# A change to a kernel

A Trainium2 kernel in raw Bass. Each change is traced through the code before it is run; then its result is given, and at the end why.

## The inputs

The reference program's inputs, by name, type and shape:

~~~text
x: float32 [2, 512, 128]
ctx_768: float32 [2, 154, 96]
g_xattn: float32 [1]
g_ffn: float32 [1]
L0_xattn_Wq: float32 [128, 128]
L0_xattn_bq: float32 [128]
L0_xattn_Wk: float32 [96, 128]
L0_xattn_bk: float32 [128]
L0_xattn_Wv: float32 [96, 128]
L0_xattn_bv: float32 [128]
L0_xattn_Wo: float32 [128, 128]
L0_xattn_bo: float32 [128]
L0_ffn_gate_w: float32 [128, 8]
L0_ffn_w1: float32 [8, 128, 512]
L0_ffn_b1: float32 [8, 512]
L0_ffn_w2: float32 [8, 512, 128]
L0_ffn_b2: float32 [8, 128]
~~~

## The kernel

This version passes the check below. Parts that the changes do not touch are left out, as marked.

~~~python
from contextlib import ExitStack
import concourse.bass as bass
from concourse import mybir
F32 = mybir.dt.float32
BF16 = mybir.dt.bfloat16
I32 = mybir.dt.int32
ALU = mybir.AluOpType
ACT = mybir.ActivationFunctionType
AX = mybir.AxisListType
P = 128
NB, NQ, C = 2, 512, 128
NK, CK = 154, 96
H, D = 16, 8
T = NB * NQ // P
TB = NQ // P
KL = NK - P
G, J = 4, 4
PR = H // 2
NBLK = T + 7
ROW = 2 * C + 4
STK = 96
NC = 6
QPART = (0, 0, 0, 1, 1, 2)
KPART = (0, 1, 2, 0, 1, 0)
KW = NB * C + NB * C // 2
U, UT = 4, 2
UQ = UT * P
E, FF = 8, 512
FC = FF // P
SCALE = float(D) ** -0.5
EPS = 1e-5
def plan():
    steps = [("ctxT", 0, 0), ("xT", 0, 0), ("k", 0, 0), ("q", 0, 0), ("kT", 0, 0), ("kLT", 0, 0), ("qT", 0, 0)]
    first = [("max", 0, k) for k in range(5 * UT)]
    steps += first[:2] + [("xT", 1, 0)] + first[2:4] + [("q", 1, 0)] + first[4:7] + [("v", 0, 0), ("qT", 1, 0)]
    steps += first[7:] + [("kT", 1, 0), ("shift", 0, 0)]
    late, slot = {}, 0
    for u in range(U):
        nxt = [("max", u + 1, k) for k in range(5 * UT)] if u + 1 < U else []
        if u == 0:
            nxt.insert(2, ("q", 2, 0))
        if u == 1:
            nxt.insert(2, ("q", 3, 0))
        for g in range(G):
            steps.append(("score", u, g))
            take = 4
            steps += nxt[:take]
            nxt = nxt[take:]
            steps += late.pop(slot, [])
            for wait, step in ((1, ("pv", u, g)), (2, ("turn", u, g))):
                late.setdefault(slot + wait, []).append(step)
            if g == G - 1:
                for wait, kind in ((3, "back"), (4, "out"), (5, "normedT"), (6, "route")):
                    late.setdefault(slot + wait, []).append((kind, u, 0))
            slot += 1
            if g == G - 2 and u + 1 < U:
                steps.append(("shift", u + 1, 0))
        if u + 2 < U:
            steps.append(("qT", u + 2, 0))
    for n in sorted(late):
        steps += late[n]
    return steps
WIDE = ("ctxT", "xT", "kT", "qT", "shift")
RING = ("k", "q", "kLT", "v", "max", "turn", "back", "out", "normedT", "route")
class Wide:
    def __init__(self, place, before):
        self.place, self.before, self.turn = place, before, None
def fillings(steps):
    last, count, open_, of = [0, 0], 0, None, {}
    held = [0, 0]
    def new():
        place = min((n for n in range(2) if open_ is None or n != open_[0].place), key=lambda n: held[n])
        return Wide(place, last[place])
    for s in steps:
        if s[0] in WIDE:
            w = new()
            count += 1
            w.turn = count
            last[w.place] = held[w.place] = count
            of[s] = [w]
        elif s[0] == "score":
            of[s] = []
            for _ in range(5):
                if open_ is None:
                    open_ = [new(), 0]
                    held[open_[0].place] = 10 ** 6
                of[s].append((open_[0], open_[1]))
                open_[1] += 1
                if open_[1] == 4:
                    count += 1
                    open_[0].turn = count
                    last[open_[0].place] = held[open_[0].place] = count
                    open_ = None
    assert open_ is None
    return of
def program(nc, a, out):
    ctx = ExitStack()
    with ctx:
        def sb(name, shape, dt=F32):
            return ctx.enter_context(nc.sbuf_tensor(name, shape, dt))
        def sem(name):
            return ctx.enter_context(nc.semaphore(name))
# ... lines 103 to 114 left out
        idf = sb("ident_f", [P, P]); idb = sb("ident_b", [P, P], BF16)
# ... lines 116 to 121 left out
        qT = sb("q_stack_T", [P, PR, T * P], BF16)
        k = sb("k_f", [P, KW]); kr = sb("k_rest", [P, KW]); kp = sb("k_parts", [P, 3, KW], BF16)
        kl = sb("k_left_f", [P, NB, C])
        ks = sb("k_stack", [P, NB * PR, 2, P], BF16)
        ksL = sb("k_left_stack", [P, NB * G, P], BF16)
        kT = sb("k_stack_T", [P, NB, H, P], BF16)
        kLT = sb("k_left_stack_T", [P, NB, G, P], BF16)
# ... lines 129 to 132 left out
        NPT = 6
        pt = sb("probs_T", [P, NPT, 4, UQ])
        oT = sb("o_T", [P, 2, UQ])
# ... lines 136 to 139 left out
        rows = nc.dram_tensor("rows", (T * P, ROW), F32, kind="Internal").ap()
# ... lines 141 to 155 left out
        olo = sb("slot_one_hot", [P, T, P], BF16); rhs = sb("block_one_hot", [P, T, 3, NBLK], BF16)
        inv = sb("slot_tokens", [P, 3, NBLK]); gi = sb("gather_index", [P, NBLK], I32)
# ... lines 158 to 161 left out
        NX = 4
        xg = sb("gathered", [P, NX, ROW]); xgT = sb("gathered_T", [P, 2, P]);
        old = qs[:].rearrange("p t r c m -> p (t r c m)").bitcast(F32)
        w1c, hb, hT = (old[:, 2 * FF * n:2 * FF * (n + 1)].rearrange("p (s f) -> p s f", s=2) for n in range(3))
        yo = old[:, 6 * FF:7 * FF].rearrange("p (s f) -> p s f", s=4)
        yb = old[:, 7 * FF:7 * FF + 2 * C].rearrange("p (s f) -> p s f", s=2)
        ring = [ctx.enter_context(nc.psum_tensor(f"ring{i}", [P, 512], F32)) for i in range(2)]
        pa = [ctx.enter_context(nc.psum_tensor(f"wide{i}", [P, 1024], F32)) for i in range(2)]
        po = [ctx.enter_context(nc.psum_tensor(f"pv{i}", [P, 512], F32)) for i in range(2)]
        wk_in = sem("wk_in"); wv_in = sem("wv_in"); bk_in = sem("bk_in"); bq_in = sem("bq_in"); bv_in = sem("bv_in")
        bo_in = sem("bo_in"); act_warm = sem("act_warm"); wide_full = sem("wide_full"); wide_free = sem("wide_free")
        cleared_cx = sem("cleared_cx"); cleared_half = sem("cleared_half"); cleared_ksL = sem("cleared_ksL")
        cleared_ks = sem("cleared_ks"); cleared_qs = sem("cleared_qs");
        cleared_v = sem("cleared_v"); cleared_ms = sem("cleared_ms"); cleared_row = sem("cleared_row")
        qs_base = sem("qs_base"); qs_equal = sem("qs_equal"); kparts_ready = sem("kparts_ready")
        ksL_ready = sem("ksL_ready"); ones_ready = sem("ones_ready")
        x_in = [sem(f"x_in{i}") for i in range(2)]
# ... lines 179 to 185 left out
        xT_ps = sem("xT_ps"); xT_ready = sem("xT_ready"); q_ps = sem("q_ps"); q_read = sem("q_read")
        qbase = sem("q_base"); qs_ready = sem("qs_ready"); qsT_ps = sem("qsT_ps"); qT_ready = sem("qT_ready")
        cT_ps = sem("cT_ps"); cT_ready = sem("cT_ready"); kv_ps = sem("kv_ps"); kv_read = sem("kv_read")
        v_ready = sem("v_ready"); ks_ready = sem("ks_ready"); ksT_ps = sem("ksT_ps"); kT_ready = sem("kT_ready")
        ring_full = sem("ring_full"); ring_free = sem("ring_free")
        score_full = sem("score_full"); probs_ready = sem("probs_ready")
        shift_ready = sem("shift_ready"); mT_ready = sem("mT_ready")
# ... lines 193 to 202 left out
        xgT_ps = sem("xgT_ps"); xgT_ready = sem("xgT_ready"); w1c_ready = sem("w1c_ready")
        h_ps = sem("h_ps"); hb_ready = sem("hb_ready"); hidden_ready = sem("hidden_ready")
        scattered = [sem(f"scattered{i}") for i in range(4)]; y_ps = sem("y_ps"); y_read = sem("y_read"); yo_ready = sem("yo_ready")
        steps = plan()
        ringed = [s for s in steps if s[0] in RING]
        fills = fillings(steps)
        exps = {}
        for s in steps:
            if s[0] == "score":
                for w, quarter in fills[s]:
                    if quarter == 3:
                        exps[w] = len(exps)
        turn_of = {n: w.turn for w, n in exps.items()}
        at_ring = {s: n for n, s in enumerate(ringed)}
        freed = [sum(x[0] != "out" for x in ringed[:n + 1]) for n in range(len(ringed))]
        units = [(u, g) for u in range(U) for g in range(G)]
        def wide_of(u, g):
            return turn_of[(5 * (G * u + g) + 4) // 4]
        block = ctx.enter_context(nc.Block())
        @block.sync
        def _(sp):
            xv = a["x"].rearrange("b (t p) c -> p (b t) c", p=P)
            sp.dma_start(x[:, 0:TB, :], xv[:, 0:TB, :]).then_inc(x_in[0], 16)
            sp.dma_start(wk[:], a["L0_xattn_Wk"]).then_inc(wk_in, 16)
            sp.dma_start(wq[:], a["L0_xattn_Wq"]).then_inc(wq_in, 16)
            sp.dma_start(bias[:, 1, :], a["L0_xattn_bk"].partition_broadcast(P)).then_inc(bk_in, 16)
            sp.dma_start(bias[:, 0, :], a["L0_xattn_bq"].partition_broadcast(P)).then_inc(bq_in, 16)
            sp.dma_start(x[:, TB:T, :], xv[:, TB:T, :]).then_inc(x_in[1], 16)
            sp.dma_start(wv[:], a["L0_xattn_Wv"]).then_inc(wv_in, 16)
            sp.dma_start(bias[:, 2, :], a["L0_xattn_bv"].partition_broadcast(P)).then_inc(bv_in, 16)
            sp.dma_start(gates[:, 0:1], a["g_xattn"].partition_broadcast(P)).then_inc(gates_in, 16)
            sp.dma_start(gates[:, 1:2], a["g_ffn"].partition_broadcast(P)).then_inc(gates_in, 16)
            sp.dma_start(bias[:, 3, :], a["L0_xattn_bo"].partition_broadcast(P)).then_inc(bo_in, 16)
            sp.dma_start(wo[:], a["L0_xattn_Wo"]).then_inc(wo_in, 16)
            sp.dma_start(gw[:], a["L0_ffn_gate_w"]).then_inc(gw_in, 16)
            sp.dma_start(b1r[:], a["L0_ffn_b1"].rearrange("e (c p) -> (e c) p", p=P)).then_inc(b1_in, 16)
            sp.dma_start(b2[:], a["L0_ffn_b2"].partition_broadcast(P)).then_inc(b2_in, 16)
            w1v = a["L0_ffn_w1"].rearrange("e d f -> d e f")
            w2v = a["L0_ffn_w2"].rearrange("e (c p) n -> p e c n", p=P)
            for h in range(2):
                es = slice(h * E // 2, (h + 1) * E // 2)
                sp.dma_start(w1[:, es, :], w1v[:, es, :]).then_inc(w1_in, 16)
                for e in range(h * E // 2, (h + 1) * E // 2):
                    sp.dma_start(w2[:, e], w2v[:, e]).then_inc(w2_in, 16)
            rv = rows.rearrange("(t p) c -> p t c", p=P)
            for u in range(U):
                sp.wait_ge(weight_ready, u + 1)
                sp.dma_start(rv[:, UT * u:UT * u + UT, :], row[:, UT * u:UT * u + UT, :]).then_inc(rows_out, 16)
        @block.scalar
        def _(act):
# ... lines 253 to 259 left out
            for s in steps:
# ... lines 261 to 280 left out
                elif kind == "qT":
                    src = bank[0:STK].bitcast(BF16).rearrange("p (t r q) -> p r t q", t=UT, r=PR)
                    o = qT[0:STK, :, UQ * u:UQ * u + UQ].rearrange("p r (t q) -> p r t q", t=UT)
                    for t in range(UT):
                        last = nc.scalar.activation(o[:, :, t, :], src[:, :, t, :], ACT.Copy)
                    last.then_inc(wide_free, 1)
                elif kind == "shift":
                    src = bank[STK:P, 0:UQ // 2].bitcast(BF16).unsqueeze(1).to_broadcast([P - STK, PR, UQ])
                    nc.scalar.activation(qT[STK:P, :, UQ * u:UQ * u + UQ], src, ACT.Copy).then_inc(wide_free, 1)
                elif kind == "q":
                    for c in (1, 2, 4):
                        act.wait_ge(qs_base, 3 * u + (1 if c < 4 else 2))
                        o = qs[:, UT * u:UT * u + UT].rearrange("p t r c m -> p (t r) c m")
                        nc.scalar.activation(o[:, :, c, :], o[:, :, 0 if c < 4 else 3, :], ACT.Copy).then_inc(qs_equal, 1)
                elif kind == "score":
                    for w, quarter in fills[s]:
                        if quarter != 3:
                            continue
                        act.wait_ge(wide_full, w.turn)
                        done = exps[w]
                        if done >= NPT:
                            act.wait_ge(pv_full, (4 * (done - NPT) + 3) // 5 + 1)
                        nc.scalar.activation(pt[:, done % NPT].rearrange("p c q -> p (c q)"), pa[w.place][:],
                                             ACT.Exp, scale=SCALE).then_inc(wide_free, 1)
# ... lines 305 to 308 left out
                elif kind == "pv":
                    act.wait_ge(pv_full, pvs + 1)
                    if pvs >= 2:
                        act.wait_ge(ring_full, at_ring[("turn", (pvs - 2) // G, (pvs - 2) % G)] + 1)
                    nc.scalar.activation(oT[:, pvs % 2, :], po[pvs % 2][:, 0:UQ], ACT.Copy).then_inc(oT_ready, 1)
                    pvs += 1
                if s == ("q", 1, 0):
                    act.wait_ge(gates_in, 32)
                    nc.scalar.activation(tg[:], gates[:], ACT.Tanh).then_inc(gates_ready, 1)
            act.wait_ge(act_warm, 1)
            nc.scalar.activation(warm[:, 1:2], warm[:, 0:1], ACT.Gelu).then_inc(act_warm, 1)
            for i in range(NBLK):
                act.wait_ge(xgT_ps, i + 1)
                if i >= 2:
                    act.wait_ge(h_ps, i - 1)
                nc.scalar.activation(xgT[:, i % 2], po[i % 2][:, 0:P], ACT.Copy).then_inc(xgT_ready, 1)
                act.wait_ge(hb_ready, i + 1)
                if i >= 2:
                    act.wait_ge(y_ps, i - 1)
                nc.scalar.activation(hT[:, i % 2], hb[:, i % 2], ACT.Gelu).then_inc(hidden_ready, 1)
        @block.gpsimd
        def _(pool):
# ... lines 331 to 353 left out
            def inverse_std(b):
                ts = slice(b * TB, (b + 1) * TB)
                pool.wait_ge(aggr, TB * (b + 1))
                nc.gpsimd.tensor_scalar(ve[:, ts], mv[:, ts, 1], EPS, None, ALU.add).then_inc(pl, 1)
                pool.wait_ge(pl, b + 1)
                pool.wait_ge(cleared_half, 1)
                nc.gpsimd.tensor_tensor(rstd[:, ts], ve[:, ts], mhalf[:, ts], ALU.pow).then_inc(rstd_ready, 1)
            inverse_std(0)
            nc.gpsimd.memset(qs[:, 0:UT, :, NC:, :], 0.0).then_inc(cleared_qs, 1)
            inverse_std(1)
            for u in range(1, U):
                nc.gpsimd.memset(qs[:, UT * u:UT * u + UT, :, NC:, :], 0.0).then_inc(cleared_qs, 1)
            nc.gpsimd.memset(v[:].rearrange("p b h m -> p (b h m)"), 0.0).then_inc(cleared_v, 1)
            nc.gpsimd.memset(vL[:].rearrange("p b g j m -> p (b g j m)"), 0.0).then_inc(cleared_v, 1)
            nc.gpsimd.memset(ms[:].rearrange("p t m -> p (t m)").bitcast(F32), 0.0).then_inc(cleared_ms, 1)
            nc.gpsimd.memset(row[:, :, 2 * C:], 0.0).then_inc(cleared_row, 1)
            pool.wait_ge(gates_ready, 1)
            pool.wait_ge(bo_in, 16)
# ... lines 372 to 399 left out
            AHEAD = 3
# ... lines 401 to 416 left out
        def _(dve):
            chain = [0]
            def link(ins):
                chain[0] += 1
                ins.then_inc(dv, 1)
                dve.wait_ge(dv, chain[0])
            def statistics(b):
                dve.wait_ge(x_in[b], 16)
                for t in range(b * TB, (b + 1) * TB):
                    last = nc.vector.bn_stats(st[:, t, :], x[:, t, :])
                link(last)
                for t in range(b * TB, (b + 1) * TB):
                    nc.vector.bn_aggr(mv[:, t, :], st[:, t, :]).then_inc(aggr, 1)
            def normalise(b):
                dve.wait_ge(rstd_ready, b + 1)
                for t in range(b * TB, (b + 1) * TB):
                    nc.vector.tensor_scalar(xn[:, t, :], x[:, t, :], mv[:, t, 0:1], rstd[:, t:t + 1],
                                            ALU.subtract, ALU.mult).then_inc(xn_ready, 1)
            nc.vector.memset(ks[:].rearrange("p n a m -> p (n a m)").bitcast(F32), 0.0).then_inc(cleared_ks, 1)
            statistics(0)
            normalise(0)
            for s in steps:
                kind, u, n = s
                if s not in at_ring:
                    continue
                r = at_ring[s]
                bank = ring[r % 2]
                if kind == "k":
                    dve.wait_ge(bk_in, 16)
                    dve.wait_ge(mask_step, 3)
# ... lines 447 to 456 left out
                    link(nc.vector.tensor_tensor(k[:, NB * C:].rearrange("p (n m) -> p n m", m=2 * D),
                                                 klj[:, :, 0:2].rearrange("p n j m -> p n (j m)"),
                                                 klj[:, :, 2:4].rearrange("p n j m -> p n (j m)"), ALU.add))
                    link(nc.vector.tensor_copy(kp[:, 0], k[:]))
                    link(nc.vector.tensor_tensor(kr[:], k[:], kp[:, 0], ALU.subtract))
                    link(nc.vector.tensor_copy(kp[:, 1], kr[:]))
                    nc.vector.tensor_tensor(kp[:, 2], kr[:], kp[:, 1], ALU.subtract).then_inc(kparts_ready, 1)
                    dve.wait_ge(kparts_ready, 1)
                    dve.wait_ge(cleared_ks, 1)
                    for c in range(NC):
                        both = ks[:, :, :, 16 * c:16 * c + 16]
                        for par in range(2):
                            src = kp[:, KPART[c], 0:NB * C].rearrange("p (n m) -> p n m", m=16)[:, :, 8 * par:8 * par + 8]
                            nc.vector.tensor_copy(both[:, :, par, 8 * par:8 * par + 8], src).then_inc(ks_ready, 1)
                    for part in range(2):
                        at = STK + H * part
                        o = ks[:].rearrange("p (b r) a m -> p b (r a m)", b=NB)[:, :, at:at + (P + 1) * (H - 1) + 1:P + 1]
                        nc.vector.memset(o, 1.0).then_inc(ks_ready, 1)
                    dve.wait_ge(cleared_ksL, 1)
                    for c in range(NC):
                        nc.vector.tensor_copy(ksL[:, :, 16 * c:16 * c + 16],
                                              kp[:, KPART[c], NB * C:].rearrange("p (n m) -> p n m", m=16)
                                              ).then_inc(ksL_ready, 1)
                elif kind == "q":
                    if u == 0:
                        dve.wait_ge(bq_in, 16)
# ... lines 483 to 569 left out
                elif kind == "route":
# ... lines 571 to 588 left out
                    link(nc.vector.reciprocal(lr[:, ts], ls[:, ts]))
                    dve.wait_ge(cleared_row, 1)
                    nc.vector.tensor_scalar(row[:, ts, 2 * C], lr[:, ts], tg[:, 1:2], None, ALU.mult).then_inc(weight_ready, 1)
            dve.wait_ge(rank_ps, 1)
            cnt = po[0][:, T * E:T * E + E]
            dve.wait_ge(oh_ready, U)
            link(nc.vector.tensor_tensor(nbk[:], cnt.unsqueeze(2).to_broadcast([P, E, T]),
                                         hi128[:, 0:T].unsqueeze(1).to_broadcast([P, E, T]), ALU.is_gt))
            link(nc.vector.tensor_reduce(nb[:], nbk[:], AX.X, ALU.add))
            link(nc.vector.tensor_tensor_scan(end[:], one8[:], nb[:], 0.0, ALU.mult, ALU.add))
            link(nc.vector.tensor_tensor(base[:], end[:], nb[:], ALU.subtract))
            link(nc.vector.scalar_tensor_tensor(sl[:], base[:].unsqueeze(1).to_broadcast([P, T, E]), float(P),
                                                po[0][:, 0:T * E].rearrange("p (t e) -> p t e", e=E), ALU.mult, ALU.add))
            link(nc.vector.tensor_tensor(sl[:], sl[:], oh[:], ALU.mult))
            link(nc.vector.tensor_reduce(slot[:], sl[:], AX.X, ALU.add))
            link(nc.vector.tensor_tensor(ge[:], slot[:].unsqueeze(2).to_broadcast([P, T, NBLK + 1]),
# ... lines 605 to 616 left out
            link(nc.vector.tensor_reduce(bef[:], bge[:], AX.X, ALU.add))
            nc.vector.tensor_scalar(be[:], bef[:], float(E - 1), None, ALU.min).then_inc(expert_ready, 1)
            dve.wait_ge(inv_ps, 1)
            link(nc.vector.tensor_copy(inv[:], po[1][:, 0:3 * NBLK].rearrange("p (a i) -> p a i", a=3)))
            link(nc.vector.scalar_tensor_tensor(tokf[:], inv[:, 2], float(P), inv[:, 1], ALU.mult, ALU.add))
            nc.vector.tensor_copy(gi[:], tokf[:]).then_inc(index_ready, 1)
            link(nc.vector.scalar_tensor_tensor(sif[:], inv[:, 0], -float(2 * T * P), tokf[:], ALU.mult, ALU.add))
            nc.vector.tensor_scalar(si[:], sif[:], float(2 * T * P), None, ALU.add).then_inc(index_ready, 1)
            dve.wait_ge(b1_ps, 1)
            nc.vector.tensor_copy(b1[:], ring[0][:, 0:E * FC]).then_inc(b1_ready, 1)
# ... lines 627 to 631 left out
            def weights(i):
                ex[i] = nc.vector.value_load(be[0:1, i:i + 1], min_val=0, max_val=E - 1)
                if i >= 2:
                    dve.wait_ge(h_ps, i - 1)
                src = w1[:].rearrange("d e f -> d (e f)")[:, bass.ds(ex[i] * FF, FF)]
                nc.vector.tensor_copy(w1c[:, i % 2, :], src).then_inc(w1c_ready, 1)
            def finish(i):
                dve.wait_ge(y_ps, i + 1)
                bsl = b2[:].rearrange("p e c -> p (e c)")[:, bass.ds(ex[i] * C, C)]
                nc.vector.tensor_tensor(yb[:, i % 2, :], ring[i % 2][:, 0:C], bsl, ALU.add).then_inc(y_read, 1)
                dve.wait_ge(y_read, i + 1)
                if i >= 4:
                    dve.wait_ge(scattered[i % 4], 16 * (i // 4))
                g = xg[:, i % NX, :]
                nc.vector.scalar_tensor_tensor(yo[:, i % 4, :], yb[:, i % 2, :], g[:, 2 * C:2 * C + 1], g[:, C:2 * C],
                                               ALU.mult, ALU.add).then_inc(yo_ready, 1)
# ... lines 648 to 661 left out
        def _(pe):
            pe.wait_ge(ident, 2)
            pvs = 0
            for s in steps:
                kind, u, n = s
                b = u * UT // TB
                uq = slice(UQ * u, UQ * u + UQ)
                if s in at_ring:
                    r = at_ring[s]
                    bank = ring[r % 2]
                    if r >= 2:
                        before = ringed[r - 2]
                        if before[0] == "out":
                            pe.wait_ge(x2_ready, before[1] + 1)
                        else:
                            pe.wait_ge(ring_free, freed[r - 2])
                if kind in WIDE:
                    w = fills[s][0]
                    wide = pa[w.place]
# ... lines 681 to 709 left out
                                                xnT[:, (UT * u + t) * P:(UT * u + t + 1) * P], wq[:], start=True, stop=True)
                    last.then_inc(ring_full, 1)
                elif kind == "kT":
                    pe.wait_ge(ks_ready, 2 * NC + 2)
                    for h in range(H):
                        last = nc.tensor.transpose(wide[:, 64 * h:64 * h + 64].bitcast(BF16), ks[:, u * PR + h // 2, h % 2, :],
                                                   idb[:])
                    last.then_inc(wide_full, 1)
                elif kind == "kLT":
                    pe.wait_ge(ksL_ready, NC)
# ... lines 720 to 748 left out
                elif kind == "shift":
                    pe.wait_ge(shift_ready, u + 1)
                    for t in range(UT):
                        last = nc.tensor.transpose(wide[:, 64 * t:64 * t + 64].bitcast(BF16), ms[:, UT * u + t, :], idb[:])
                    last.then_inc(wide_full, 1)
                elif kind == "score":
                    if n == 0:
                        pe.wait_ge(wide_free, fills[("shift", u, 0)][0].turn)
                    for c, (w, quarter) in enumerate(fills[s]):
                        if quarter == 0 and w.before:
                            pe.wait_ge(wide_free, w.before)
                        o = pa[w.place][:, UQ * quarter:UQ * quarter + UQ]
                        if c < J:
                            h = J * n + c
                            last = nc.tensor.matmul(o, kT[:, b, h, :], qT[:, h // 2, uq], start=True, stop=True)
                        else:
                            for half in range(2):
                                last = nc.tensor.matmul(o[64 * half:64 * half + 64, :],
                                                        kLT[:, b, n, 64 * half:64 * half + 64],
                                                        qT[:, 2 * n + half, uq], start=True, stop=True)
                        if quarter == 3:
                            last.then_inc(wide_full, 1)
                elif kind == "pv":
                    pe.wait_ge(wide_free, wide_of(u, n))
                    pe.wait_ge(v_ready, 3 + 2 * J)
                    if pvs >= 2:
                        pe.wait_ge(oT_ready, pvs - 1)
                    c0 = 5 * (G * u + n)
                    pieces = [pt[:, ((c0 + c) // 4) % NPT, (c0 + c) % 4, :] for c in range(5)]
                    o = po[pvs % 2]
                    nc.tensor.matmul(o[:, 0:UQ], vL[:, b, n].rearrange("p j m -> p (j m)"), pieces[4],
                                     start=True, stop=False, skip_group_check=True)
                    for j in range(J):
# ... lines 782 to 807 left out
                elif kind == "route":
# ... lines 809 to 813 left out
                    last.then_inc(ring_full, 1)
            pe.wait_ge(oT_ready, U * G)
            pe.wait_ge(consts2, 6)
            pe.wait_ge(oh_ready, U)
            flat = oh[:].rearrange("p t e -> p (t e)")
            nc.tensor.matmul(po[0][:, 0:T * E], tri[:], flat, start=True, stop=False, skip_group_check=True)
            for d in range(1, T):
                nc.tensor.matmul(po[0][:, d * E:T * E], ones[:], flat[:, 0:(T - d) * E], start=False, stop=True,
                                 skip_group_check=True)
            for t in range(T):
                last = nc.tensor.matmul(po[0][:, T * E:T * E + E], ones[:], flat[:, t * E:(t + 1) * E], start=False, stop=True,
                                        skip_group_check=True)
            last.then_inc(rank_ps, 1)
            pe.wait_ge(b1_in, 16)
            pe.wait_ge(ring_free, freed[-1])
            nc.tensor.transpose(ring[0][:, 0:E * FC], b1r[:], idf[0:E * FC, 0:E * FC]).then_inc(b1_ps, 1)
            pe.wait_ge(olo_ready, T + 2)
            for t in range(T):
                last = nc.tensor.matmul(po[1][:, 0:3 * NBLK], olo[:, t, :], rhs[:, t].rearrange("p a i -> p (a i)"),
                                        start=(t == 0), stop=(t == T - 1))
            last.then_inc(inv_ps, 1)
            pe.wait_ge(index_ready, 1)
# ... lines 836 to 838 left out
            def turn_rows(i):
                pe.wait_ge(gathered[i % NX], 16 * (i // NX + 1))
                if i >= 2:
                    pe.wait_ge(xgT_ready, i - 1)
                nc.tensor.transpose(po[i % 2][:, 0:P], xg[:, i % NX, 0:C], idf[:]).then_inc(xgT_ps, 1)
            def first_half(i):
                pe.wait_ge(xgT_ready, i + 1)
                pe.wait_ge(w1c_ready, i + 1)
                if i >= 2:
                    pe.wait_ge(hb_ready, i - 1)
                for c in range(FC):
                    last = nc.tensor.matmul(pa[i % 2][:, c * P:(c + 1) * P], w1c[:, i % 2, c * P:(c + 1) * P], xgT[:, i % 2],
                                            start=True, stop=True)
                last.then_inc(h_ps, 1)
# ... lines 853 to 856 left out
            for i in range(NBLK):
# ... lines 858 to 863 left out
                if i >= 2:
                    pe.wait_ge(y_read, i - 1)
                for c in range(FC):
                    last = nc.tensor.matmul(ring[i % 2][:, 0:C], hT[:, i % 2, c * P:(c + 1) * P],
                                            w2f[:, bass.ds(e * (FC * C) + c * C, C)], start=(c == 0), stop=(c == FC - 1))
                last.then_inc(y_ps, 1)
NAMES = ["x", "ctx_768", "g_xattn", "g_ffn", "L0_xattn_Wq", "L0_xattn_bq", "L0_xattn_Wk", "L0_xattn_bk",
         "L0_xattn_Wv", "L0_xattn_bv", "L0_xattn_Wo", "L0_xattn_bo", "L0_ffn_gate_w", "L0_ffn_w1",
         "L0_ffn_b1", "L0_ffn_w2", "L0_ffn_b2"]
def kernel(**inputs):
# ... lines 874 to 878 left out
    for name in NAMES:
        arr = np.ascontiguousarray(inputs[name])
        arrays[f"in_{name}"] = arr
        a[name] = nc.dram_tensor(f"in_{name}", arr.shape, mybir.dt.from_np(arr.dtype), kind="ExternalInput").ap()
    out = nc.dram_tensor("out_x", (NB, NQ, C), F32, kind="ExternalOutput").ap()
# ... lines 884 to 887 left out
~~~

## The check

Each version is built for the chip and then run in the instruction-level simulator with its race detector on. The run must end, and the outputs must be finite and agree with the reference within bounds. A version can fail by a data race, a semaphore race, a deadlock, NaN or inf, wrong values, a read of memory that it has not written, or a refusal by the build. The simulator fills memory that was never written with NaN and refuses most reads of bytes that still belong to an earlier tile. The race detector takes semaphore waits and drains, with what follows from them, as order. Queue order serves between TensorE's matmuls and transposes, except in the row-tile case below; on another engine it does not order a compute instruction's write after an earlier compute instruction's read, whatever the distance. It also counts as data races, when nothing orders them, two engines on one PSUM bank and 32-partition quadrant, reads included; two matmuls from different row tiles of one tiling mode into one bank and quadrant; and two Pool instructions in which different Q7 cores both read or both write the same 16 partitions, the cores being counted from each operand's start partition. A wait on an engine's compute instruction covers its earlier compute instructions. Most reads of SBUF or PSUM bytes last written under another tensor's name are refused, padding included.

## Change 1, to the kernel above

~~~diff
--- before.py
+++ after.py
@@ -16,6 +16,7 @@
 KL = NK - P
 G, J = 4, 4
 PR = H // 2
+RB = 3
 NBLK = T + 7
 ROW = 2 * C + 4
 STK = 96
@@ -25,41 +26,45 @@
 KW = NB * C + NB * C // 2
 U, UT = 4, 2
 UQ = UT * P
+CH = 5 * G
 E, FF = 8, 512
 FC = FF // P
 SCALE = float(D) ** -0.5
 EPS = 1e-5
 def plan():
-    steps = [("ctxT", 0, 0), ("xT", 0, 0), ("k", 0, 0), ("q", 0, 0), ("kT", 0, 0), ("kLT", 0, 0), ("qT", 0, 0)]
+    steps = [("ctxT", 0, 0), ("xT", 0, 0), ("k", 0, 0), ("q", 0, 0), ("kT", 0, 0), ("qT", 0, 0), ("kLT", 0, 0)]
     first = [("max", 0, k) for k in range(5 * UT)]
-    steps += first[:2] + [("xT", 1, 0)] + first[2:4] + [("q", 1, 0)] + first[4:7] + [("v", 0, 0), ("qT", 1, 0)]
-    steps += first[7:] + [("kT", 1, 0), ("shift", 0, 0)]
-    late, slot = {}, 0
+    steps += first[:4] + [("xT", 1, 0)] + first[4:] + [("q", 1, 0), ("shift", 0, 0), ("v", 0, 0), ("qT", 1, 0)]
+    at = {}
+    def put(when, *step):
+        at.setdefault(when, []).append(step)
     for u in range(U):
-        nxt = [("max", u + 1, k) for k in range(5 * UT)] if u + 1 < U else []
+        t0 = CH * u
+        if u + 1 < U:
+            for k in range(5 * UT):
+                put(t0 + PLAN["max0"] + k * PLAN["maxn"] // 8, "max", u + 1, k)
+            put(t0 + PLAN["shift"], "shift", u + 1, 0)
+        if u + 2 < U:
+            put(t0 + PLAN["q"], "q", u + 2, 0)
+            put(t0 + PLAN["qT"], "qT", u + 2, 0)
         if u == 0:
-            nxt.insert(2, ("q", 2, 0))
-        if u == 1:
-            nxt.insert(2, ("q", 3, 0))
+            put(t0 + PLAN["kT"], "kT", 1, 0)
         for g in range(G):
-            steps.append(("score", u, g))
-            take = 4
-            steps += nxt[:take]
-            nxt = nxt[take:]
-            steps += late.pop(slot, [])
-            for wait, step in ((1, ("pv", u, g)), (2, ("turn", u, g))):
-                late.setdefault(slot + wait, []).append(step)
-            if g == G - 1:
-                for wait, kind in ((3, "back"), (4, "out"), (5, "normedT"), (6, "route")):
-                    late.setdefault(slot + wait, []).append((kind, u, 0))
-            slot += 1
-            if g == G - 2 and u + 1 < U:
-                steps.append(("shift", u + 1, 0))
-        if u + 2 < U:
-            steps.append(("qT", u + 2, 0))
-    for n in sorted(late):
-        steps += late[n]
+            full = 4 * ((5 * g + 4) // 4) + 3
+            when = t0 + full + PLAN["pv"]
+            put(when, "pv", u, g)
+            put(when + PLAN["turn"], "turn", u, g)
+        when += PLAN["turn"]
+        for kind in ("back", "out", "normedT", "route"):
+            when += PLAN[kind]
+            put(when, kind, u, 0)
+    for n in range(max(at) + 1):
+        if n < U * CH:
+            steps.append(("score", n // CH, n % CH))
+        steps += at.get(n, [])
     return steps
+PLAN = {"max0": 1, "maxn": 12, "shift": 16, "q": 2, "qT": 8, "kT": 5, "pv": 3, "turn": 3, "back": 3, "out": 2,
+        "normedT": 5, "route": 2}
 WIDE = ("ctxT", "xT", "kT", "qT", "shift")
 RING = ("k", "q", "kLT", "v", "max", "turn", "back", "out", "normedT", "route")
 class Wide:
@@ -79,18 +84,16 @@
             last[w.place] = held[w.place] = count
             of[s] = [w]
         elif s[0] == "score":
-            of[s] = []
-            for _ in range(5):
-                if open_ is None:
-                    open_ = [new(), 0]
-                    held[open_[0].place] = 10 ** 6
-                of[s].append((open_[0], open_[1]))
-                open_[1] += 1
-                if open_[1] == 4:
-                    count += 1
-                    open_[0].turn = count
-                    last[open_[0].place] = held[open_[0].place] = count
-                    open_ = None
+            if open_ is None:
+                open_ = [new(), 0]
+                held[open_[0].place] = 10 ** 6
+            of[s] = [(open_[0], open_[1])]
+            open_[1] += 1
+            if open_[1] == 4:
+                count += 1
+                open_[0].turn = count
+                last[open_[0].place] = held[open_[0].place] = count
+                open_ = None
     assert open_ is None
     return of
 def program(nc, a, out):
@@ -165,14 +168,15 @@
         w1c, hb, hT = (old[:, 2 * FF * n:2 * FF * (n + 1)].rearrange("p (s f) -> p s f", s=2) for n in range(3))
         yo = old[:, 6 * FF:7 * FF].rearrange("p (s f) -> p s f", s=4)
         yb = old[:, 7 * FF:7 * FF + 2 * C].rearrange("p (s f) -> p s f", s=2)
-        ring = [ctx.enter_context(nc.psum_tensor(f"ring{i}", [P, 512], F32)) for i in range(2)]
+        ring = [ctx.enter_context(nc.psum_tensor(f"ring{i}", [P, 512], F32)) for i in range(RB)]
         pa = [ctx.enter_context(nc.psum_tensor(f"wide{i}", [P, 1024], F32)) for i in range(2)]
-        po = [ctx.enter_context(nc.psum_tensor(f"pv{i}", [P, 512], F32)) for i in range(2)]
+        pvb = ctx.enter_context(nc.psum_tensor("pv", [P, 512], F32))
+        po = [pvb[:, 0:UQ], pvb[:, UQ:2 * UQ]]
         wk_in = sem("wk_in"); wv_in = sem("wv_in"); bk_in = sem("bk_in"); bq_in = sem("bq_in"); bv_in = sem("bv_in")
         bo_in = sem("bo_in"); act_warm = sem("act_warm"); wide_full = sem("wide_full"); wide_free = sem("wide_free")
         cleared_cx = sem("cleared_cx"); cleared_half = sem("cleared_half"); cleared_ksL = sem("cleared_ksL")
         cleared_ks = sem("cleared_ks"); cleared_qs = sem("cleared_qs");
-        cleared_v = sem("cleared_v"); cleared_ms = sem("cleared_ms"); cleared_row = sem("cleared_row")
+        cleared_v = sem("cleared_v"); shift_spread = sem("shift_spread"); cleared_ms = sem("cleared_ms"); cleared_row = sem("cleared_row")
         qs_base = sem("qs_base"); qs_equal = sem("qs_equal"); kparts_ready = sem("kparts_ready")
         ksL_ready = sem("ksL_ready"); ones_ready = sem("ones_ready")
         x_in = [sem(f"x_in{i}") for i in range(2)]
@@ -186,7 +190,7 @@
         xT_ps = sem("xT_ps"); xT_ready = sem("xT_ready"); q_ps = sem("q_ps"); q_read = sem("q_read")
         qbase = sem("q_base"); qs_ready = sem("qs_ready"); qsT_ps = sem("qsT_ps"); qT_ready = sem("qT_ready")
         cT_ps = sem("cT_ps"); cT_ready = sem("cT_ready"); kv_ps = sem("kv_ps"); kv_read = sem("kv_read")
-        v_ready = sem("v_ready"); ks_ready = sem("ks_ready"); ksT_ps = sem("ksT_ps"); kT_ready = sem("kT_ready")
+        v_ready = sem("v_ready"); ks_ready = [sem(f"ks_ready{b}") for b in range(NB)]; ksT_ps = sem("ksT_ps"); kT_ready = sem("kT_ready")
         ring_full = sem("ring_full"); ring_free = sem("ring_free")
         score_full = sem("score_full"); probs_ready = sem("probs_ready")
         shift_ready = sem("shift_ready"); mT_ready = sem("mT_ready")
@@ -208,10 +212,8 @@
         fills = fillings(steps)
         exps = {}
         for s in steps:
-            if s[0] == "score":
-                for w, quarter in fills[s]:
-                    if quarter == 3:
-                        exps[w] = len(exps)
+            if s[0] == "score" and fills[s][0][1] == 3:
+                exps[fills[s][0][0]] = len(exps)
         turn_of = {n: w.turn for w, n in exps.items()}
         at_ring = {s: n for n, s in enumerate(ringed)}
         freed = [sum(x[0] != "out" for x in ringed[:n + 1]) for n in range(len(ringed))]
@@ -219,6 +221,12 @@
         def wide_of(u, g):
             return turn_of[(5 * (G * u + g) + 4) // 4]
         block = ctx.enter_context(nc.Block())
+        def stack_k(copy, b, c):
+            for par in range(2):
+                src = kp[:, KPART[c], b * C:(b + 1) * C].rearrange("p (n m) -> p n m", m=2 * D)
+                own = slice(D * par, D * par + D)
+                o = ks[:, b * PR:(b + 1) * PR, par, 16 * c:16 * c + 16]
+                copy(o[:, :, own], src[:, :, own]).then_inc(ks_ready[b], 1)
         @block.sync
         def _(sp):
             xv = a["x"].rearrange("b (t p) c -> p (b t) c", p=P)
@@ -285,17 +293,22 @@
                         last = nc.scalar.activation(o[:, :, t, :], src[:, :, t, :], ACT.Copy)
                     last.then_inc(wide_free, 1)
                 elif kind == "shift":
-                    src = bank[STK:P, 0:UQ // 2].bitcast(BF16).unsqueeze(1).to_broadcast([P - STK, PR, UQ])
-                    nc.scalar.activation(qT[STK:P, :, UQ * u:UQ * u + UQ], src, ACT.Copy).then_inc(wide_free, 1)
+                    src = bank[STK:P, 0:UQ // 2].bitcast(BF16).unsqueeze(1).to_broadcast([P - STK, 2, UQ])
+                    nc.scalar.activation(qT[STK:P, 0:2, UQ * u:UQ * u + UQ], src, ACT.Copy).then_inc(wide_free, 1)
+                elif kind == "k":
+                    act.wait_ge(kparts_ready, 1)
+                    act.wait_ge(cleared_ks, 1)
+                    for c in range(NC):
+                        if KPART[c] == 0:
+                            stack_k(nc.scalar.copy, 0, c)
                 elif kind == "q":
                     for c in (1, 2, 4):
                         act.wait_ge(qs_base, 3 * u + (1 if c < 4 else 2))
                         o = qs[:, UT * u:UT * u + UT].rearrange("p t r c m -> p (t r) c m")
                         nc.scalar.activation(o[:, :, c, :], o[:, :, 0 if c < 4 else 3, :], ACT.Copy).then_inc(qs_equal, 1)
                 elif kind == "score":
-                    for w, quarter in fills[s]:
-                        if quarter != 3:
-                            continue
+                    w, quarter = fills[s][0]
+                    if quarter == 3:
                         act.wait_ge(wide_full, w.turn)
                         done = exps[w]
                         if done >= NPT:
@@ -360,7 +373,14 @@
                 nc.gpsimd.tensor_tensor(rstd[:, ts], ve[:, ts], mhalf[:, ts], ALU.pow).then_inc(rstd_ready, 1)
             inverse_std(0)
             nc.gpsimd.memset(qs[:, 0:UT, :, NC:, :], 0.0).then_inc(cleared_qs, 1)
+            pool.wait_ge(kparts_ready, 3)
+            for c in range(NC):
+                nc.gpsimd.tensor_copy(ksL[:, :, 16 * c:16 * c + 16],
+                                      kp[:, KPART[c], NB * C:].rearrange("p (n m) -> p n m", m=16)).then_inc(ksL_ready, 1)
             inverse_std(1)
+            pool.wait_ge(cleared_ks, 1)
+            for c in range(NC):
+                stack_k(nc.gpsimd.tensor_copy, 1, c)
             for u in range(1, U):
                 nc.gpsimd.memset(qs[:, UT * u:UT * u + UT, :, NC:, :], 0.0).then_inc(cleared_qs, 1)
             nc.gpsimd.memset(v[:].rearrange("p b h m -> p (b h m)"), 0.0).then_inc(cleared_v, 1)
@@ -437,10 +457,15 @@
             normalise(0)
             for s in steps:
                 kind, u, n = s
+                if kind == "shift":
+                    uq = slice(UQ * u, UQ * u + UQ)
+                    dve.wait_ge(wide_free, fills[s][0].turn)
+                    nc.vector.tensor_copy(qT[STK:P, 2:, uq], qT[STK:P, 0:1, uq].to_broadcast([P - STK, PR - 2, UQ])
+                                          ).then_inc(shift_spread, 1)
                 if s not in at_ring:
                     continue
                 r = at_ring[s]
-                bank = ring[r % 2]
+                bank = ring[r % RB]
                 if kind == "k":
                     dve.wait_ge(bk_in, 16)
                     dve.wait_ge(mask_step, 3)
@@ -457,26 +482,22 @@
                     link(nc.vector.tensor_tensor(k[:, NB * C:].rearrange("p (n m) -> p n m", m=2 * D),
                                                  klj[:, :, 0:2].rearrange("p n j m -> p n (j m)"),
                                                  klj[:, :, 2:4].rearrange("p n j m -> p n (j m)"), ALU.add))
-                    link(nc.vector.tensor_copy(kp[:, 0], k[:]))
+                    nc.vector.tensor_copy(kp[:, 0], k[:]).then_inc(kparts_ready, 1)
+                    dve.wait_ge(kparts_ready, 1)
                     link(nc.vector.tensor_tensor(kr[:], k[:], kp[:, 0], ALU.subtract))
-                    link(nc.vector.tensor_copy(kp[:, 1], kr[:]))
+                    nc.vector.tensor_copy(kp[:, 1], kr[:]).then_inc(kparts_ready, 1)
+                    dve.wait_ge(kparts_ready, 2)
                     nc.vector.tensor_tensor(kp[:, 2], kr[:], kp[:, 1], ALU.subtract).then_inc(kparts_ready, 1)
-                    dve.wait_ge(kparts_ready, 1)
+                    dve.wait_ge(kparts_ready, 3)
                     dve.wait_ge(cleared_ks, 1)
                     for c in range(NC):
-                        both = ks[:, :, :, 16 * c:16 * c + 16]
-                        for par in range(2):
-                            src = kp[:, KPART[c], 0:NB * C].rearrange("p (n m) -> p n m", m=16)[:, :, 8 * par:8 * par + 8]
-                            nc.vector.tensor_copy(both[:, :, par, 8 * par:8 * par + 8], src).then_inc(ks_ready, 1)
-                    for part in range(2):
-                        at = STK + H * part
-                        o = ks[:].rearrange("p (b r) a m -> p b (r a m)", b=NB)[:, :, at:at + (P + 1) * (H - 1) + 1:P + 1]
-                        nc.vector.memset(o, 1.0).then_inc(ks_ready, 1)
-                    dve.wait_ge(cleared_ksL, 1)
-                    for c in range(NC):
-                        nc.vector.tensor_copy(ksL[:, :, 16 * c:16 * c + 16],
-                                              kp[:, KPART[c], NB * C:].rearrange("p (n m) -> p n m", m=16)
-                                              ).then_inc(ksL_ready, 1)
+                        if KPART[c]:
+                            stack_k(nc.vector.tensor_copy, 0, c)
+                    for b in range(NB):
+                        for part in range(2):
+                            at = STK + H * part
+                            o = ks[:, b * PR:(b + 1) * PR].rearrange("p r a m -> p (r a m)")[:, at:at + (P + 1) * (H - 1) + 1:P + 1]
+                            nc.vector.memset(o, 1.0).then_inc(ks_ready[b], 1)
                 elif kind == "q":
                     if u == 0:
                         dve.wait_ge(bq_in, 16)
@@ -638,7 +659,7 @@
             def finish(i):
                 dve.wait_ge(y_ps, i + 1)
                 bsl = b2[:].rearrange("p e c -> p (e c)")[:, bass.ds(ex[i] * C, C)]
-                nc.vector.tensor_tensor(yb[:, i % 2, :], ring[i % 2][:, 0:C], bsl, ALU.add).then_inc(y_read, 1)
+                nc.vector.tensor_tensor(yb[:, i % 2, :], ring[i % RB][:, 0:C], bsl, ALU.add).then_inc(y_read, 1)
                 dve.wait_ge(y_read, i + 1)
                 if i >= 4:
                     dve.wait_ge(scattered[i % 4], 16 * (i // 4))
@@ -668,13 +689,13 @@
                 uq = slice(UQ * u, UQ * u + UQ)
                 if s in at_ring:
                     r = at_ring[s]
-                    bank = ring[r % 2]
-                    if r >= 2:
-                        before = ringed[r - 2]
+                    bank = ring[r % RB]
+                    if r >= RB:
+                        before = ringed[r - RB]
                         if before[0] == "out":
                             pe.wait_ge(x2_ready, before[1] + 1)
                         else:
-                            pe.wait_ge(ring_free, freed[r - 2])
+                            pe.wait_ge(ring_free, freed[r - RB])
                 if kind in WIDE:
                     w = fills[s][0]
                     wide = pa[w.place]
@@ -710,7 +731,7 @@
                                                 xnT[:, (UT * u + t) * P:(UT * u + t + 1) * P], wq[:], start=True, stop=True)
                     last.then_inc(ring_full, 1)
                 elif kind == "kT":
-                    pe.wait_ge(ks_ready, 2 * NC + 2)
+                    pe.wait_ge(ks_ready[u], 2 * NC + 2)
                     for h in range(H):
                         last = nc.tensor.transpose(wide[:, 64 * h:64 * h + 64].bitcast(BF16), ks[:, u * PR + h // 2, h % 2, :],
                                                    idb[:])
@@ -754,20 +775,23 @@
                 elif kind == "score":
                     if n == 0:
                         pe.wait_ge(wide_free, fills[("shift", u, 0)][0].turn)
-                    for c, (w, quarter) in enumerate(fills[s]):
-                        if quarter == 0 and w.before:
-                            pe.wait_ge(wide_free, w.before)
-                        o = pa[w.place][:, UQ * quarter:UQ * quarter + UQ]
-                        if c < J:
-                            h = J * n + c
-                            last = nc.tensor.matmul(o, kT[:, b, h, :], qT[:, h // 2, uq], start=True, stop=True)
-                        else:
-                            for half in range(2):
-                                last = nc.tensor.matmul(o[64 * half:64 * half + 64, :],
-                                                        kLT[:, b, n, 64 * half:64 * half + 64],
-                                                        qT[:, 2 * n + half, uq], start=True, stop=True)
-                        if quarter == 3:
-                            last.then_inc(wide_full, 1)
+                    if n == 5:
+                        pe.wait_ge(shift_spread, u + 1)
+                    w, quarter = fills[s][0]
+                    g, c = n // 5, n % 5
+                    if quarter == 0 and w.before:
+                        pe.wait_ge(wide_free, w.before)
+                    o = pa[w.place][:, UQ * quarter:UQ * quarter + UQ]
+                    if c < J:
+                        h = J * g + c
+                        last = nc.tensor.matmul(o, kT[:, b, h, :], qT[:, h // 2, uq], start=True, stop=True)
+                    else:
+                        for half in range(2):
+                            last = nc.tensor.matmul(o[64 * half:64 * half + 64, :],
+                                                    kLT[:, b, g, 64 * half:64 * half + 64],
+                                                    qT[:, 2 * g + half, uq], start=True, stop=True)
+                    if quarter == 3:
+                        last.then_inc(wide_full, 1)
                 elif kind == "pv":
                     pe.wait_ge(wide_free, wide_of(u, n))
                     pe.wait_ge(v_ready, 3 + 2 * J)
@@ -864,7 +888,7 @@
                 if i >= 2:
                     pe.wait_ge(y_read, i - 1)
                 for c in range(FC):
-                    last = nc.tensor.matmul(ring[i % 2][:, 0:C], hT[:, i % 2, c * P:(c + 1) * P],
+                    last = nc.tensor.matmul(ring[i % RB][:, 0:C], hT[:, i % 2, c * P:(c + 1) * P],
                                             w2f[:, bass.ds(e * (FC * C) + c * C, C)], start=(c == 0), stop=(c == FC - 1))
                 last.then_inc(y_ps, 1)
 NAMES = ["x", "ctx_768", "g_xattn", "g_ffn", "L0_xattn_Wq", "L0_xattn_bq", "L0_xattn_Wk", "L0_xattn_bk",
~~~

### Trace

1. The hunks, in order.
- Constants: `RB = 3`, `CH = 20`.
- `plan()`: one score step per 256-column chunk; other steps placed by slot from `PLAN`; `("kT", 1, 0)` moves to slot 5.
- `fillings`, `exps`: one quarter of a `Wide` per score step.
- PSUM: `ring` grows to three banks; `po[0]` and `po[1]` become column halves of one tensor `pvb`.
- Semaphores: `shift_spread` new; `ks_ready` split per batch.
- `stack_k`: copies `kp` into `ks`, increments `ks_ready[b]`.
- ScalarE: shift copy covers `qT[STK:P, 0:2]` only; new `k` step stacks the `KPART == 0` columns; score test flattened.
- Pool: takes the `ksL` copies and the stacking of batch 1.
- VectorE: spreads the shift to `qT[STK:P, 2:]`; `r % RB`; `kparts_ready` counts 1, 2, 3; memsets per batch; `ksL` copies and `dve.wait_ge(cleared_ksL, 1)` removed.
- `finish` and the second expert matmul: `ring[i % RB]`.
- TensorE: ring waits at `r - RB`; `ks_ready[u]`; `shift_spread` wait at `n == 5`.

2. PSUM space. Three `ring` banks, two `wide` tensors of two banks each, one `pv` bank: 3 + 4 + 1 = 8 banks, which fits.

3. `kparts_ready` and `ks_ready`. VectorE waits for each `kparts_ready` increment before making the next. ScalarE reads `kp[:, 0]` after 1, Pool all parts after 3. `KPART = (0, 1, 2, 0, 1, 0)`: ScalarE takes c = 0, 3, 5 (6 increments), VectorE c = 1, 2, 4 (6) plus 2 memsets, so `ks_ready[0]` ends at 14 = `2 * NC + 2`. `ks_ready[1]` gets 12 from Pool and 2 memsets, also 14. Both waits ask for the full total, so no partial count meets them. Copies write columns below 96, memsets columns from `STK` up, and all three engines wait on `cleared_ks`.

4. The removed wait on `cleared_ksL`. Pool now writes `ksL[:, :, 16 * c:16 * c + 16]` with `pool.wait_ge(kparts_ready, 3)` printed directly in front. Is the clearing memset ordered before it? The memset and any wait on it lie in lines left out, so this stays open.

5. Pool against Pool. The new `ksL` and `ks` copies start at partition 0 for both operands, so each Q7 core keeps its own 16 partitions, and the writes are to disjoint columns. All operands are in SBUF, legal for Pool. `pool.wait_ge(kparts_ready, 3)` now stands before `inverse_std(1)`; `kparts_ready` comes from the `k` step, the first ring step on VectorE. The call of `statistics(1)` is left out, so no cycle can be shown there.

6. The shift spread. ScalarE writes `qT[96:128, 0:2, uq]` and increments `wide_free`; VectorE waits for that turn, reads pair 0, writes pairs 2 to 7. TensorE chunks n = 0..3 read `qT[:, h // 2]` with h = 0..3, pairs 0 and 1; n = 4 reads `2 * g + half` = 0, 1. Chunk n = 5 has g = 1, h = 4, pair 2, and `pe.wait_ge(shift_spread, u + 1)` precedes it. The one-input copy is SBUF to SBUF from partition 96 on both sides. Closed by that wait.

7. Wide places with finer interleaving. Quarters open at slots 0, 4, 8, 12, 16 of each unit. `shift` at slot 16 arrives with one wide open and takes the other place; it closes first and gets the earlier turn, and both engines increment in step order (shift at 16, exp at 19). `kT` at slot 5 and `qT` at slot 8 behave alike. The TensorE wait on `w.before` for WIDE steps is left out.

8. Slots of `pv`. `full` = 7, 11, 15, 19 for g = 0..3, so `pv` falls at slots 10, 14, 18, 22 and `turn` at 13, 17, 21, 25; unit 1 has `pv` at 30. Exp number `done` = 6 (slot 27) waits `pv_full >= 3 // 5 + 1 = 1`, met at slot 10; `done` = 19 waits 55 // 5 + 1 = 12, and `pv` number 12 is at slot 62, before slot 79. No cycle.

9. The shared `pv` bank in attention. ScalarE reads `po[pvs % 2][:, 0:UQ]` after `pv_full >= pvs + 1` and increments `oT_ready`. TensorE writes the next one with only
`if pvs >= 2: pe.wait_ge(oT_ready, pvs - 1)`.
At pvs = 1 it writes `pvb[:, 256:512]` with no `oT_ready` wait while copy 0 reads `pvb[:, 0:256]`: one bank, the same quadrants. The Trainium skill, page "PSUM — Partial Sum Buffer", states that two engines on one bank and quadrant collide even on disjoint columns. Does another wait order them? `pe.wait_ge(wide_free, wide_of(u, n))`: `wide_of(0, 1)` is exp number 9 // 4 = 2, issued on ScalarE at slot 11, after copy 0 at slot 10. A wait on that instruction covers the earlier copy. For pvs = 2: exp 3 at slot 15, copy 1 at slot 14. For pvs = 3: exp 4 at 19, copy 2 at 18. For pvs = 4: exp 6 at 27, copy 3 at 22. Last, pvs = 15 (slot 82): exp 19 at 79, copy 14 at 78. The suspicion closes on every trip. Each group's `start=True` clears the bank's bits only after the earlier group has ended.

10. The routing tail. `pe.wait_ge(oT_ready, U * G)` frees the bank for the rank matmuls into `po[0][:, 0:72]`. VectorE reads `cnt` and `po[0][:, 0:T * E]` after `rank_ps`. The `inv` matmuls write `po[1][:, 0:45]`, now the same bank, after `pe.wait_ge(olo_ready, T + 2)`. The producers of `olo_ready` are left out; `olo` holds slot one-hots and `slot` comes through `link` after those reads, so no race can be shown here.

11. The expert loop. `turn_rows(i)` writes `po[i % 2][:, 0:P]` after `gathered` and
`if i >= 2: pe.wait_ge(xgT_ready, i - 1)`.
ScalarE reads `po[i % 2][:, 0:P]` after `xgT_ps >= i + 1`, then increments `xgT_ready`. Trip 0 writes columns 0:128, trip 1 columns 256:384 of the same bank, all 128 partitions. `turn_rows(1)` has no wait on `xgT_ready`, so copy 0 and transpose 1 are unordered by its own lines. At i = 7 the wait is for 6, covering copy 5 but not copy 6, which reads the bank. At i = 14 the wait is for 13, leaving copy 13. Only `first_half(i - 1)`, which waits `xgT_ready >= i`, would order them if issued before `turn_rows(i)`. The call order is left out. The printed wait reaches two trips back, which is sized for two separate banks and would be redundant if `first_half(i - 1)` always came first. On the printed lines the pair is open.

12. `ring[i % RB]` in the expert loop. Trip i waits `y_read >= i - 1`, covering read i - 2, hence i - 3, the last user of that bank; read i - 1 is in another bank. Writer and `finish` index alike.

13. Weighing. The attention-phase bank sharing closes through `wide_of`, and the counts agree. Earliest open place is the `ksL` clearing of step 4, which if unordered is also a data race but cannot be shown. The printed fault is step 11: a TensorE transpose and a ScalarE copy on the one `pv` bank with no printed order from trip 1 on. The forecast is a data race of the PSUM bank kind at `turn_rows(1)`.

Verdict before the run: it fails with a data race (chance of passing: 14 in 100).

### Result

The version failed with a data race.

~~~text
PsumBankConflict: PSUM bank conflict (core 0): PE WRITE(pv) and the earlier Activation READ(pv) both use PSUM bank 7, partitions 0-31, and nothing orders them: the earlier instruction is Activation instruction #84 and engine PE is only synchronized with Activation instructions through #82.
Prior Instruction I-270 : ACT Activation wait:S[xgT_ps]>=1 out=[dt.float32@gathered_T_set:[[256, 128], [1, 128]]] in=[dt.float32@pv_set:[[512, 128], [1, 128]], 0, 1, 0] func=ActivationFunctionType.Copy  update:S[xgT_ready]++1
Current Instruction I-2446 :  PE Matmult wait:S[gathered1]>=16 out=[dt.float32@pv_set+256:[[512, 128], [1, 128]]] in=[dt.float32@ident_f_set:[[128, 128], [1, 128]], dt.float32@gathered_set+260:[[1040, 128], [1, 128]]] start_tensor_calc=True stop_tensor_calc=True is_transpose=True tile_size=(128, 128) tile_position=(0, 0)  update:S[xgT_ps]++1
~~~

## Trying a fix

Step 11 found this fault. I-2446 is the transpose of `turn_rows(1)` into `pv_set+256`; I-270, Activation #84, is copy 0 from `pv_set`; PE is synchronized only through #82. The shared bank needs `xgT_ready >= i` from trip 1 on.

~~~diff
--- before.py
+++ after.py
@@ -863,6 +863,6 @@
             def turn_rows(i):
                 pe.wait_ge(gathered[i % NX], 16 * (i // NX + 1))
-                if i >= 2:
-                    pe.wait_ge(xgT_ready, i - 1)
+                if i >= 1:
+                    pe.wait_ge(xgT_ready, i)
                 nc.tensor.transpose(po[i % 2][:, 0:P], xg[:, i % NX, 0:C], idf[:]).then_inc(xgT_ps, 1)
             def first_half(i):
~~~

Transpose i now follows copy i - 1, and copy i already follows transpose i through `xgT_ps`, so the two engines alternate on the bank. The new risk is a deadlock: for i >= 2, copy i - 1 follows Gelu i - 2, which needs `first_half(i - 2)` issued before `turn_rows(i)`. The call order is left out; a lead of two trips is likely and satisfies this. Step 4 also remains open. Chance of passing: 85 in 100.

The patched version passed the check.

The pass confirms that `xgT_ready >= i` closes the pair of step 11 in the simulator (not run on a chip) and that the new wait causes no deadlock. The try guessed the left-out call order to rule that deadlock out; the pass shows only that the actual order allows the wait. The patch cures the fault and keeps the shared bank. It gives up the overlap of transpose i with copy i - 1.

## Why change 1 failed

The deciding rule is in the Trainium skill, page "PSUM — Partial Sum Buffer": two engines on one bank and quadrant at once collide even on disjoint columns, with status 1004 and mostly wrong reads. A chip would be harmed whenever the two overlap (not run). Before the change `pv0` and `pv1` were separate banks, so the wait that reaches two trips back covered the last reader of the bank being written.

The trace in hindsight. Step 11 decided it and holds. It rested on the left-out call order; the message settles that `first_half(0)` does not order the pair. Steps 4, 5, 7 and 10 also rested on left-out lines. The patched version leaves those places as they were and passed, so none of their doubts was a fault under this check, the `cleared_ksL` doubt included. The closure of step 9 is borne out too, since the patched version keeps both halves of `pvb` in attention with the waits that step names.

To carry over. When two alternating PSUM buffers are folded into one bank, recheck every user of them, later phases included: a wait that reaches only two trips back does not by itself order the previous trip's reader before the next TensorE write to that bank, so another wait must order them, as in step 9, or the wait must reach one trip back.
